# A change to a kernel

A Trainium2 kernel in raw Bass. Each change is traced through the code before it is run; then its result is given, and at the end why.

## The inputs

From the reference program:

~~~python
kernel_name = 'mk_xattn_ffn_d1_seqx_r4_7cbf67'
~~~

The reference program's inputs, by name, type and shape:

~~~text
x: float32 [32, 256, 256]
ctx_1024: float32 [32, 256, 256]
L0_xattn_Wq1: float32 [256, 512]
L0_xattn_Wk1: float32 [256, 512]
L0_xattn_Wv1: float32 [256, 512]
L0_xattn_Wq2: float32 [256, 512]
L0_xattn_Wk2: float32 [256, 512]
L0_xattn_Wv2: float32 [256, 512]
L0_xattn_alpha_attn: float32 []
L0_xattn_Wout: float32 [512, 256]
L0_xattn_bout: float32 [256]
L0_ffn_gate_w: float32 [16, 256]
L0_ffn_w1: float32 [16, 256, 128]
L0_ffn_w3: float32 [16, 256, 128]
L0_ffn_w2: float32 [16, 128, 256]
~~~

## The kernel

This version passes the check below. Parts that the changes do not touch are left out, as marked.

~~~python
import math
from contextlib import ExitStack
import concourse.bass as bass
from concourse import mybir
F32 = mybir.dt.float32
F32R = mybir.dt.float32r
U32 = mybir.dt.uint32
I32 = mybir.dt.int32
BF16 = mybir.dt.bfloat16
ALU = mybir.AluOpType
ACT = mybir.ActivationFunctionType
AX = mybir.AxisListType
P = 128
TOP_K = 4
EPS = 1e-5
HEAD_DIM = 64
# ... lines 17 to 19 left out
def flat(ap):
    names = " ".join("abcd"[:len(ap.shape) - 1])
    return ap.rearrange(f"p {names} -> p ({names})")
def spread(ap, axis, shape):
    return ap.unsqueeze(axis).to_broadcast(shape)
# ... lines 25 to 28 left out
def xattn_moe_kernel(nc, x, ctx, Wq1, Wk1, Wv1, Wq2, Wk2, Wv2, alpha_attn, Wout, bout,
                     gate_w, w1, w3, w2, out):
    B, S, D = x.shape
    INNER = Wq1.shape[1]
    E, _, I = w1.shape
    KT = D // P
    ST = S // P
    PAIRS = INNER // P
    STEPS = 2 * PAIRS
# ... lines 38 to 40 left out
    TOKENS = B * S
    TT = TOKENS // P
    GROUP = 2 * P
    REGION = TOKENS
    ROW = D + 4
    GROUPS = TOKENS * TOP_K // GROUP + E
    MOST = TOKENS // GROUP
# ... lines 48 to 54 stand in the diff
    assert math.frexp(SCALE)[0] == 0.5
    assert GROUPS % LOADS == 0 and GROUPS >= 3 * LOADS
    ROUTER_STEPS = 20
    x_rows = nc.dram_tensor("x_rows", [E * REGION + E * GROUP, ROW], F32, kind="Internal").ap()
    y_rows = nc.dram_tensor("y_rows", [DUMP + 2 * E * GROUP, D], F32, kind="Internal").ap()
    mid_rows = nc.dram_tensor("mid_rows", [TOKENS, D], F32, kind="Internal").ap()
    with ExitStack() as stack:
        def sb(name, shape, dt=F32, stack=stack):
            return stack.enter_context(nc.sbuf_tensor(name, shape, dt))
        def ps(name, shape, dt=F32, stack=stack):
            return stack.enter_context(nc.psum_tensor(name, shape, dt))
        def sem(name):
            return stack.enter_context(nc.semaphore(name))
# ... lines 68 to 72 left out
        ident = sb("ident", [P, P])
        before = sb("before", [P, P], BF16)
# ... lines 75 to 79 left out
        expert = sb("expert", [P, E])
        region = sb("region", [P, E])
        base = sb("base", [P, E])
        target = sb("target", [P, ST, TOP_K])
        table_row = sb("table_row", [1, 2, TC * P], I32)
        fills = sb("fills", [P, MOST])
        tri = sb("tri", [P, E, E])
# ... lines 87 to 92 stand in the diff
            qT = [[sb(f"qT{d}_{part}", [P, PAIRS, S], F32R, a) for part in ("hi", "lo")] for d in range(2)]
            kT = [[sb(f"kT{d}_{part}", [P, PAIRS, S], F32R, a) for part in ("hi", "lo")] for d in range(2)]
            val = [sb(f"val{d}", [P, ST, INNER], stack=a) for d in range(2)]
            rowsT = [[sb(f"rowsT{i}_{part}", [P, KT, S], F32R, a) for part in ("hi", "lo")] for i in range(2)]
# ... lines 97 to 101 left out
            x_mid = sb("x_mid", [P, ST, D], stack=a)
# ... lines 103 to 105 left out
            routed = sb("routed", [P, ST, TOP_K, ROW], stack=a)
# ... lines 107 to 133 left out
            full = small("full", [P, E])
# ... lines 135 to 140 left out
            table_f = small("table_f", [P, 2, FIRST])
        with ExitStack() as later:
            wgu_lo = sb("wgu_lo", [P, E, KT, 2, I], F32R, later)
# ... lines 144 to 154 stand in the diff
                past = plan("past", [P, E])
                pastn = plan("pastn", [P, E])
                tail = plan("tail", [P, E])
                usedn = plan("usedn", [P, E])
                texp = plan("texp", [P, 1])
                tstart = plan("tstart", [P, 1])
# ... lines 161 to 167 stand in the diff
            actT = [[sb(f"actT_hi{i}", [P, 2, P], F32R, later), sb(f"actT_lo{i}", [P, 2, P], F32R, later)]
                    for i in range(2)]
            y_out = [sb(f"y_out{i}", [P, 2, D], stack=later) for i in range(4)]
# ... lines 171 to 175 left out
        with ExitStack() as a:
            p_s = ps("p_s", [P, 4, 2 * S], stack=a)
            p_pt = ps("p_pt", [P, 2, 2 * S], stack=a)
            p_av = ps("p_av", [P, 2 * S], stack=a)
            p_x = ps("p_x", [P, 2 * S], stack=a)
        p_xt = ps("p_xt", [P, 2, 2, KT, P])
        p_gu = ps("p_gu", [P, 2, 2, 2 * I])
        p_at = ps("p_at", [P, 2, 512])
        p_y = ps("p_y", [P, 2, 2, D])
        sems = {}
        def new(*names):
            for n in names:
                sems[n] = sem(n)
            return [sems[n] for n in names] if len(names) > 1 else sems[names[0]]
        LATE_SLOTS = E // 2 + E // 4
        early_in = [sem(f"early_in{i}") for i in range(4)]
        middle_in = sem("middle_in")
        late_in = [sem(f"late_in{i}") for i in range(LATE_SLOTS)]
# ... lines 194 to 202 stand in the diff
        z_back = sem("z_back")
        out_stored = sem("out_stored")
        consts_set, al_set, early_hi, early_lo, middle_hi, late_lo, gate_t, gate_hi, gate_lo = new(
# ... lines 206 to 209 left out
        scores_done, nmx_set, exp_done, inv_set, normed_p = new(
# ... lines 211 to 213 left out
        stats_set, mv_set, ve_set, rstd_set, ln1_set, ln2_set, x_res_set = new(
            "stats_set", "mv_set", "ve_set", "rstd_set", "ln1_set", "ln2_set", "x_res_set")
        moe_t, moeT_hi, moeT_lo, logits_done, logits_read, router_step, router_exp, places_done, copies_set = new(
            "moe_t", "moeT_hi_set", "moeT_lo_set", "logits_done", "logits_read", "router_step", "router_exp",
            "places_done", "copies_set")
        plan_step = new("plan_step")
# ... lines 220 to 251 left out
        MIDDLE = len(middle)
        late = []
# ... lines 254 to 259 left out
        LATE = len(late)
        def arrived(pieces, slots, n):
            return 16 * sum(len(pieces[m][1]) for m in range(n % slots, n + 1, slots))
        def norm1(b):
            return 1 if isinstance(b, int) and b == 0 else 2 * b
        def norm2(b, cur):
            return 2 * b + 1 if cur else 2 * b
# ... lines 267 to 281 left out
        def stage_a(eng, body):
            body(-1, True, False, False, False)
            body(0, True, True, False, False)
            body(1, True, True, True, False)
            with eng.Fori(2, B - 1) as b:
                body(b, True, True, True, True)
            body(B - 1, False, True, True, True)
            body(B, False, False, True, True)
            body(B + 1, False, False, False, True)
        def stage_b(eng, body, before=0, after=3):
            for j in range(-before, LOADS):
                body(j, j % LOADS)
            with eng.Fori(1, GROUPS // LOADS - 1) as q:
                for r in range(LOADS):
                    body(LOADS * q + r, r)
            for j in range(GROUPS - LOADS, GROUPS + after):
                body(j, j % LOADS)
# ... lines 299 to 304 stand in the diff
            eng.dma_start(to[:, :, D:ROW].bitcast(I32), pad_target[:, n, :, :],
                          allow_slow_non_contiguous=True).then_inc(filled, 16)
        FILLED = 32 * E
        LAST_ROW = E * REGION + (E - 1) * GROUP
# ... lines 309 to 314 stand in the diff
            if isinstance(batches, int) and batches > B - 2:
                eng.wait_ge(last_sent, 16 * ST * TOP_K * (batches - (B - 2)))
        @block.sync
        def _(sp):
            sp.dma_start(rows[:, :, :], ctx_dram[0]).then_inc(ctx_landed, 16)
            sp.dma_start(gate_rows[:, :], gate_w).then_inc(const_in, 16)
            sp.dma_start(bias[:, :], bout.rearrange("(a n) -> a n", a=1).to_broadcast([P, D])).then_inc(const_in, 16)
            sp.dma_start(al[:, 0:1], alpha_attn.rearrange("(a n) -> a n", a=1).to_broadcast([P, 1])).then_inc(const_in, 16)
# ... lines 323 to 359 left out
            sp.wait_ge(proj_done, PROJS * B)
            for n in range(LATE):
                load_piece(late, n, late_in[n])
            rows_gone(sp, B - 2)
# ... lines 364 to 369 stand in the diff
            rows_gone(sp, B)
            sp.wait_ge(table_set, 1)
# ... lines 372 to 375 left out
            def next_group(q, r):
                wait_alone(sp, xg_t, LOADS * (q - 1) + r + 1)
                sp.wait_ge(y_sent[r % 4], 32 * (LOADS // 4 * (q - 1) + r // 4 + 1))
                load_group(LOADS * q + r, r)
            def load_z(b, landed):
                sp.dma_start(z[b][:, :, :], mid_dram[b]).then_inc(landed, 16)
            sp.wait_ge(mid_stored, 16 * B)
            for q in (1, 2):
                for r in range(LOADS):
                    next_group(q, r)
                    if LOADS * (q - 1) + r < Z_AHEAD:
                        load_z(LOADS * (q - 1) + r, z_back)
            with sp.Fori(3, GROUPS // LOADS) as q:
                for r in range(LOADS):
                    next_group(q, r)
            for i in range(4):
                sp.wait_ge(y_sent[i], 32 * (GROUPS // 4))
# ... lines 393 to 399 left out
        def _(pool):
# ... lines 401 to 404 left out
            pool.affine_select(out=ident[:, :], in_=ident[:, :], compare_op=ALU.not_equal, fill=1.0,
                               base=0, pattern=[[-1, P]], channel_multiplier=1).then_inc(consts_set, 1)
            pool.affine_select(out=before[:, :], in_=before[:, :], compare_op=ALU.is_gt, fill=0.0,
                               base=0, pattern=[[1, P]], channel_multiplier=-1).then_inc(consts_set, 1)
            pool.iota(pad_target[:, :, :, :], [[GROUP, 2 * E], [P, 2], [0, ROW - D]], base=DUMP, channel_multiplier=1).then_inc(consts_set, 1)
            pool.memset(mhalf[:, :], -0.5).then_inc(consts_set, 1)
            for t, pattern, start, mult in (
# ... lines 412 to 420 left out
                pool.iota(t, pattern, base=start, channel_multiplier=mult,
                          allow_small_or_imprecise_dtypes=True).then_inc(consts_set, 1)
            pool.wait_ge(const_in, 16 * N_CONST)
# ... lines 424 to 433 stand in the diff
                for h, t in [(h, t) for h in heads for t in range(ST)]:
                    g = 2 * h + t
                    pool.tensor_tensor(pr[:, h, t, :], pr[:, h, t, :], rc[:, g:g + 1].to_broadcast([P, S]),
# ... lines 437 to 455 stand in the diff
                if prev and not cur:
# ... lines 457 to 470 stand in the diff
                    normalise(b, 2)
                    normalise(b, 3)
# ... lines 473 to 487 left out
        def _(act):
# ... lines 489 to 520 left out
            def exps(b, u, tiles=range(4)):
                act.wait_ge(nmx_set, STEPS * b + u + 1)
                wait(act, pt_done, 2 * (STEPS * b + u - 1))
                wait(act, inv_set, STEPS * b + u - 1)
# ... lines 525 to 529 left out
            def iteration(b, nxt, cur, prev, old):
                pb = b - 1
# ... lines 532 to 538 stand in the diff
                    proj_evac(b, 1, flat(qT[0][0][:, 2:4, :]))
                    proj_evac(b, 3, flat(kT[1][0][:, 2:4, :]))
                    proj_evac(b, 8, flat(qT[1][0][:, 0:2, :]))
# ... lines 542 to 575 left out
                    exps(b, 4, (0, 1))
                if prev:
# ... lines 578 to 583 stand in the diff
                    middle_piece(b, 0, 5)
                if nxt:
                    proj_evac(b + 1, 2, flat(kT[1][0][:, 0:2, :]))
                    act.wait_ge(x_t, b + 2)
                    act.copy(flat(rowsT[1][0][:, :, :]), p_pt[:, 0, :]).then_inc(rowsT_hi, 1)
# ... lines 589 to 595 left out
                    middle_piece(b, 0, 8)
                if prev:
# ... lines 598 to 603 stand in the diff
                if cur:
                    probsT_out(b, 5)
                    exps(b, 7)
            def context_hi(b):
                act.wait_ge(ctx_t, b + 1)
# ... lines 609 to 619 stand in the diff
                    act.wait_ge(xg_t, j + 2)
                    wait(act, gu_done, j)
                    act.copy(flat(xgT[i][0][:, :, :, :]), flat(p_xt[:, i, :, :, :])).then_inc(xgT_hi, 1)
                if exists(j - 1):
                    i = (r + 1) % 2
                    act.wait_ge(gu_done, j)
                    wait(act, act_t, j - 2)
                    act.activation(gated[i][:, :, :], p_gu[:, i, :, 0:I], ACT.Tanh, scale=0.5).then_inc(tanh_done, 1)
                if exists(j - 3):
                    i = (r + 1) % 2
                    act.wait_ge(act_t, j - 2)
                    wait(act, down_done, j - 4)
                    act.copy(flat(actT[i][0][:, :, :]), p_at[:, i, 0:2 * P]).then_inc(actT_hi, 1)
                if exists(j - 5):
                    i, o = (r + 1) % 2, (r - 5) % 4
# ... lines 635 to 641 stand in the diff
            act.wait_ge(out_stored, 16 * B)
        @block.vector
        def _(dve):
            dve.wait_ge(al_set, 1)
            dve.tensor_scalar(alphas[:, 0:1], al[:, 1:2], 0.5, 0.5, ALU.mult, ALU.add).then_inc(al_set, 1)
            dve.tensor_scalar(alphas[:, 1:2], al[:, 1:2], -0.5, 0.5, ALU.mult, ALU.add).then_inc(al_set, 1)
# ... lines 648 to 655 left out
            def norm_stats(n, src):
                for t in range(ST):
                    last = dve.bn_stats(stats[:, t, :], src[:, t, :])
# ... lines 659 to 665 left out
            def norm_apply(n, src, dst, done):
                dve.wait_ge(rstd_set, n)
                for t in range(ST):
                    last = dve.tensor_scalar(dst(t), src[:, t, :], mv[:, t, 0:1], rstd[:, t:t + 1],
                                             ALU.subtract, ALU.mult)
                last.then_inc(done, 1)
            def late_pieces(first, end):
                for n in range(first, end):
                    dve.wait_ge(late_in[n], arrived(late, LATE_SLOTS, n))
                    slot, _, hi, lo = late[n]
                    dve.tensor_tensor(lo, slot, hi.bitcast(F32), ALU.subtract).then_inc(late_lo, 1)
# ... lines 677 to 714 left out
            def route(m):
# ... lines 716 to 718 left out
                dve.tensor_tensor(place[:, :, :], p_x[:, 64:64 + ST * E].rearrange("p (t e) -> p t e", t=ST),
                                  spread(base[:, :], 1, [P, ST, E]), ALU.add).then_inc(router_step, 1)
                dve.wait_ge(router_step, step + 14)
                dve.tensor_tensor(base[:, :], p_x[:, 96:96 + E], base[:, :], ALU.add).then_inc(router_step, 1)
                dve.tensor_tensor(onehot[:, :, :, :], onehot[:, :, :, :], spread(place[:, :, :], 2, TE),
                                  ALU.mult).then_inc(router_step, 1)
# ... lines 725 to 732 stand in the diff
            def row_max(b, u):
                dve.wait_ge(scores_done, STEPS * b + nth_scores(u))
                i = u % 2
                wait(dve, exp_done, 4 * (STEPS * b + u - 1))
                dve.tensor_reduce(nmx[i][:, :], p_s[:, 2 * i:2 * i + 2, :].rearrange("p h (t k) -> p (h t) k", t=ST),
                                  AX.X, ALU.max, negate=True).then_inc(nmx_set, 1)
            def normalise(b, u):
                i = u % 2
                dve.wait_ge(exp_done, 4 * (STEPS * b + u + 1))
                wait(dve, normed_p, 4 * (STEPS * b + u - 1))
                dve.reciprocal(inv[i][:, :], sums[i][:, :]).then_inc(inv_set, 1)
# ... lines 744 to 747 left out
            def early_rest(m):
                dve.wait_ge(early_hi, m + 1)
                slot, _, hi, lo, factor = early[m]
# ... lines 751 to 776 left out
            def first_rows():
# ... lines 778 to 786 left out
                dve.tensor_tensor(past_f[:, :, :], past_f[:, :, :], spread(full[:, :], 1, FE),
                                  ALU.mult).then_inc(first_step, 1)
                dve.tensor_tensor(used[:, :], used[:, :], full[:, :], ALU.min).then_inc(first_step, 1)
                dve.tensor_scalar(trow_f[:, :], table_f[:, 1, :], float(REGION), None, ALU.mult).then_inc(first_step, 1)
                dve.wait_ge(first_step, 13)
                dve.tensor_reduce(tstart_f[:, :], past_f[:, :, :], AX.X, ALU.add).then_inc(first_step, 1)
                dve.wait_ge(first_step, 14)
                dve.tensor_tensor(tstart_f[:, :], first_no[:, :], tstart_f[:, :], ALU.subtract).then_inc(first_step, 1)
# ... lines 795 to 807 stand in the diff
                    proj_rest(b, 7, half(kT[0], 1))
                if old:
# ... lines 810 to 816 left out
                if prev:
                    probsT_out(pb, STEPS - 2)
                if cur:
# ... lines 820 to 826 stand in the diff
                    normalise(b, 1)
                    proj_rest(b, 9, half(qT[1], 1))
                    row_max(b, 2)
                    probsT_out(b, 0)
                    row_max(b, 3)
# ... lines 832 to 838 stand in the diff
                    dve.tensor_tensor(flat(x_mid[:, :, :]), p_x[:, :], flat(x_res[:, :, :]),
# ... lines 840 to 849 stand in the diff
                if cur and not nxt:
                    first_counts()
# ... lines 852 to 863 left out
                if nxt:
                    dve.wait_ge(ctx_t, b + 2)
                    norm_apply(norm1(b + 1), x_in, lambda t: rows[:, t, :], ln1_set)
                if cur:
# ... lines 868 to 874 stand in the diff
                if cur:
                    row_max(b, 5)
                    normalise(b, 4)
                if nxt:
                    dve.wait_ge(rowsT_hi, 2 * b + 4)
                    dve.tensor_tensor(flat(rowsT[1][1][:, :, :]), p_pt[:, 0, :],
                                      flat(rowsT[1][0][:, :, :]).bitcast(F32), ALU.subtract).then_inc(rowsT_lo, 1)
# ... lines 882 to 888 stand in the diff
                    late_pieces(0, 1)
# ... lines 890 to 895 left out
                if prev:
                    router_top(pb)
                if nxt:
# ... lines 899 to 940 stand in the diff
                    dve.wait_ge(xgT_hi, j + 2)
                    dve.tensor_tensor(flat(xgT[i][1][:, :, :, :]), flat(p_xt[:, i, :, :, :]),
                                      flat(xgT[i][0][:, :, :, :]).bitcast(F32), ALU.subtract).then_inc(xgT_lo, 1)
                if exists(j - 1):
                    dve.wait_ge(tanh_done, j)
                    dve.scalar_tensor_tensor(gated[i][:, :, :], gated[i][:, :, :], 1.0, p_gu[:, i, :, 0:I],
                                             ALU.add, ALU.mult).then_inc(gate_step, 1)
                    dve.wait_ge(gate_step, j)
                    dve.tensor_tensor(gated[i][:, :, :], p_gu[:, i, :, I:2 * I], gated[i][:, :, :],
# ... lines 950 to 960 stand in the diff
                    dve.wait_ge(z_back, 16 * Z_AHEAD)
                for k in range(TOP_K):
                    for t in range(ST):
                        if k:
                            dve.wait_ge(z_step, ST * TOP_K * b + ST * k + t - 1)
                        dve.scalar_tensor_tensor(z[b][:, t, :], y_in[b % 4][:, t, k, :],
                                                 share[:, ST * b + t, k:k + 1], z[b][:, t, :],
                                                 ALU.mult, ALU.add).then_inc(z_step, 1)
        @block.tensor
        def _(pe):
            pe.wait_ge(consts_set, 17)
            pe.wait_ge(const_in, 16 * N_CONST)
            for k in range(KT):
                last = pe.transpose(p_x[:, k * E:(k + 1) * E], gate_rows[:, k * P:(k + 1) * P], ident[0:E, 0:E])
            last.then_inc(gate_t, 1)
            PASSES = ((0, 0), (0, 1), (1, 0))
            def transpose_rows(dst, src):
                for k in range(KT):
                    for t in range(ST):
                        mm = pe.transpose(dst[:, k * S + t * P:k * S + (t + 1) * P],
                                          src(t)[:, k * P:(k + 1) * P], ident[:, :])
                return mm
# ... lines 983 to 1063 left out
            def attend(b, u):
# ... lines 1065 to 1071 left out
                for k in range(ST):
                    for h in range(2):
                        r = HEAD_DIM * h
                        c = p * P + r
                        mm = pe.matmul(p_av[r:r + HEAD_DIM, 0:S], val[d][:, k, c:c + HEAD_DIM], probsT[u % 2][:, h, k, :],
# ... lines 1077 to 1079 left out
            def context_t(b):
# ... lines 1081 to 1085 left out
                transpose_rows(p_x, lambda t: rows[:, t, :]).then_inc(ctx_t, 1)
            def rows_t(b):
                pe.wait_ge(ln1_set, b + 1)
                wait(pe, pt_out_a, STEPS * (b - 1) + 4)
                transpose_rows(p_pt[:, 0, :], lambda t: rows[:, t, :]).then_inc(x_t, 1)
            def moe_rows_t(m, cur):
# ... lines 1092 to 1098 stand in the diff
                if part == 0 and old:
                    pe.wait_ge(router_step, ROUTER_STEPS * (b - 1) + 15)
                if isinstance(b, int) and b == 0:
                    pe.wait_ge(wout_in, 16)
                for t, c in OUT_PARTS[part]:
                    mm = pe.matmul(p_x[:, t * D:(t + 1) * D], attnT[:, c, t * P:(t + 1) * P], wout[:, c, :],
# ... lines 1105 to 1128 left out
            def iteration(b, nxt, cur, prev, old):
# ... lines 1130 to 1174 left out
                if cur:
# ... lines 1176 to 1178 left out
                    scores(b, 4)
                    scores(b, 5)
# ... lines 1181 to 1186 stand in the diff
                    project(b + 1, 2)
# ... lines 1188 to 1193 stand in the diff
                    else:
                        pe.wait_ge(attn_out, PAIRS * b + 1)
# ... lines 1196 to 1201 left out
                    if prev:
                        pe.wait_ge(router_step, ROUTER_STEPS * pb + 1)
                    probs_t(b, 4)
                if nxt:
                    project(b + 1, 6)
# ... lines 1207 to 1222 stand in the diff
                return pe.value_load(table_row[0:1, 1, bass.ds(j, 1)], min_val=0, max_val=E - 1)
            experts = {}
# ... lines 1225 to 1236 stand in the diff
                    pe.wait_ge(xg_in[(r + 2) % LOADS], xg_loads(j + 2, r + 2))
                    wait(pe, xgT_lo, j + 1)
                    for n in range(2):
                        for k in range(KT):
                            mm = pe.transpose(p_xt[:, i, n, k, :], xg[(r + 2) % LOADS][:, n, k * P:(k + 1) * P], ident[:, :])
                    mm.then_inc(xg_t, 1)
                if exists(j):
                    experts[r] = expert_of(j)
                    pe.wait_ge(xgT_lo, j + 1)
                    wait(pe, act_set, j - 1)
                    for n in range(2):
                        m = 0
                        for k in range(KT):
                            for h, a in PASSES:
                                mm = pe.matmul(p_gu[:, i, n, :], xgT[i][h][:, n, k, :],
                                               wgu[a][:, bass.ds(experts[r], 1), k, :, :].rearrange("p e g i -> p (e g i)"),
                                               start=(m == 0), stop=(m == 5))
                                m += 1
                    mm.then_inc(gu_done, 1)
# ... lines 1256 to 1261 stand in the diff
                if exists(j - 4):
                    pe.wait_ge(actT_lo, j - 3)
                    wait(pe, y_set, j - 5)
                    for n in range(2):
                        for m, (h, a) in enumerate(PASSES):
                            mm = pe.matmul(p_y[:, i, n, :], actT[i][h][:, n, :],
                                           wdn[a][:, bass.ds(experts[(r - 4) % LOADS], 1), :].rearrange("p e d -> p (e d)"),
                                           start=(m == 0), stop=(m == 2))
# ... lines 1270 to 1276 stand in the diff
def kernel(**inputs):
    import numpy as _np
# ... lines 1279 to 1292 left out
~~~

## The check

Each version is built for the chip and then run in the instruction-level simulator with its race detector on. The run must end, and the outputs must be finite and agree with the reference within bounds. A version can fail by a data race, a semaphore race, a deadlock, NaN or inf, wrong values, a read of memory that it has not written, or a refusal by the build. The simulator fills memory that was never written with NaN and refuses most reads of bytes that still belong to an earlier tile.

## Change 1, to the kernel above

~~~diff
--- before.py
+++ after.py
@@ -48,7 +48,7 @@
     DUMP = TOKENS * TOP_K
     PIECE = KT * INNER
     LOADS = 16
-    FIRST = LOADS // 2
+    FIRST = 3 * LOADS // 4
     Z_AHEAD = 24
     TC = -(-GROUPS // P)
     assert B > E + 2 and S == 2 * P and D == 2 * P and INNER == 4 * P and I == P and B >= 4 and B % 4 == 0
@@ -87,6 +87,8 @@
         group_no = sb("group_no", [P, 1])
         place_no = sb("place_no", [P, 1])
         used = sb("used", [P, E])
+        left = sb("left", [P, E])
+        counted = sb("counted", [P, E])
         first_row = sb("first_row", [1, 2, FIRST], I32)
         with ExitStack() as a:
             wp = [sb("wp_hi", [P, 6, KT, INNER], F32R, a), sb("wp_lo", [P, 6, KT, INNER], F32R, a)]
@@ -144,11 +146,13 @@
             wdn_lo = sb("wdn_lo", [P, E, D], F32R, later)
             wgu = [wgu_hi, wgu_lo]
             wdn = [wdn_hi, wdn_lo]
-            xg_more = [sb(f"xg{i}", [P, 2, ROW], stack=later) for i in range(LOADS // 2, LOADS)]
+            xg_more = sb("xg_more", [P, LOADS // 2, 2, ROW], stack=later)
+            assert LOADS - FIRST == 4 and ST * TOP_K == 8
+            routed_last = xg_more[:, FIRST - LOADS // 2:, :, :].rearrange("p (t a) b r -> p t (a b) r", t=ST)
             with ExitStack() as planning:
                 plan = lambda name, shape, dt=F32: sb(name, shape, dt, planning)
                 count = plan("count", [P, E])
-                over = plan("over", [P, E, MOST])
+                over = plan("over", [P, E, 3])
                 ngroups = plan("ngroups", [P, E])
                 trin = plan("trin", [P, E, E])
                 ends = plan("ends", [P, E])
@@ -161,7 +165,8 @@
                 table = plan("table", [P, 2, TC])
             z_first = [sb(f"z_ahead{i}", [P, ST, D], stack=later) for i in range(11)]
             sb("filler", [P, PAIRS * S * 8 + ST * INNER * 2 - LOADS // 2 * 2 * ROW - 11 * ST * D], stack=later)
-            xg = [sb(f"xg{i}", [P, 2, ROW], stack=later) for i in range(LOADS // 2)] + xg_more
+            xg = [sb(f"xg{i}", [P, 2, ROW], stack=later) for i in range(LOADS // 2)]
+            xg += [xg_more[:, i, :, :] for i in range(LOADS // 2)]
             xgT = [[sb(f"xgT_hi{i}", [P, 2, KT, P], F32R, later), sb(f"xgT_lo{i}", [P, 2, KT, P], F32R, later)]
                    for i in range(2)]
             gated = [sb(f"gated{i}", [P, 2, I], stack=later) for i in range(2)]
@@ -194,9 +199,10 @@
         wout_in = new("wout_in")
         const_in, x_landed, ctx_landed, mid_stored, rows_sent = new(
             "const_in", "x_landed", "ctx_landed", "mid_stored", "rows_sent")
-        pads_filled, table_t, table_set = new("pads_filled", "table_t", "table_set")
+        pads_filled, table_set = new("pads_filled", "table_set")
         last_sent, first_step, first_set = new("last_sent", "first_step", "first_set")
         spares_filled = new("spares_filled")
+        late_lo_down = new("late_lo_down")
         xg_in = [sem(f"xg_in{i}") for i in range(LOADS)]
         y_sent = [sem(f"y_sent{i}") for i in range(4)]
         y_back = [sem(f"y_back{i}") for i in range(4)]
@@ -299,6 +305,7 @@
         def exists(j):
             return not isinstance(j, int) or 0 <= j < GROUPS
         PLAN = 15
+        TABLE_AT = 5
         def fill_pad(eng, first, n, filled):
             to = x_rows[first:first + GROUP, :].rearrange("(n p) d -> p n d", p=P)
             eng.dma_start(to[:, :, 0:D], spread(bias[:, :], 1, [P, 2, D])).then_inc(filled, 16)
@@ -309,6 +316,8 @@
         def load_rows(eng, r, row):
             eng.dma_start(xg[r][:, :, 0:D + 1],
                           x_rows[bass.ds(row, GROUP), 0:D + 1].rearrange("(n p) d -> p n d", p=P)).then_inc(xg_in[r], 16)
+        def rows_to_send(m):
+            return routed_last if isinstance(m, int) and m == B - 1 else routed
         def rows_gone(eng, batches):
             wait(eng, rows_sent, 16 * ST * TOP_K * min(batches, B - 2) if isinstance(batches, int)
                  else 16 * ST * TOP_K * batches)
@@ -364,6 +373,8 @@
             sp.wait_ge(x_res_set, B)
             sp.wait_ge(first_set, 1)
             for r in range(FIRST):
+                if r == LOADS // 2:
+                    sp.wait_ge(scores_done, STEPS * B)
                 load_rows(sp, r, sp.value_load(first_row[0:1, 0, r:r + 1], min_val=0, max_val=LAST_ROW))
             iteration(B, False, True)
             sp.wait_ge(spares_filled, FILLED)
@@ -424,10 +435,10 @@
             def rsqrt(n):
                 pool.wait_ge(ve_set, n)
                 pool.tensor_tensor(rstd[:, :], ve[:, :], mhalf[:, :], ALU.pow).then_inc(rstd_set, 1)
-            def send(i, last):
+            def send(i, to_send, last):
                 t, k = i // TOP_K, i % TOP_K
                 pool.indirect_dma_start(x_rows, bass.IndirectOffsetOnAxis(ap=slot_i[:, t, k:k + 1], axis=0),
-                                        routed[:, t, k, :], None).then_inc(last_sent if last else rows_sent, 16)
+                                        to_send[:, t, k, :], None).then_inc(last_sent if last else rows_sent, 16)
             def normalise(b, u, heads=(0, 1)):
                 pool.wait_ge(inv_set, STEPS * b + u + 1)
                 pr, rc = probs[u % 2], inv[u % 2]
@@ -437,19 +448,20 @@
                                        ALU.mult).then_inc(normed_p, 1)
             def iteration(b, nxt, cur, prev, old):
                 last = isinstance(b, int) and b >= B
-                if prev:
-                    normalise(b - 1, STEPS - 1, (0,))
+                to_send = rows_to_send(b - 2)
+                if prev:
+                    normalise(b - 1, STEPS - 1, (0,) if cur else (0, 1))
                 if old:
                     pool.wait_ge(pads_filled, FILLED)
                     wait_alone(pool, router_step, ROUTER_STEPS * (b - 1))
                     wait_alone(pool, copies_set, b - 1)
                     for i in range(2):
-                        send(i, last)
-                if prev:
+                        send(i, to_send, last)
+                if prev and cur:
                     normalise(b - 1, STEPS - 1, (1,))
                 if old:
                     for i in range(2, 5):
-                        send(i, last)
+                        send(i, to_send, last)
                 if cur:
                     normalise(b, 0)
                     normalise(b, 1)
@@ -457,14 +469,20 @@
                     rsqrt(norm2(b, cur))
                 if old:
                     for i in range(5, 7):
-                        send(i, last)
+                        send(i, to_send, last)
                 if cur:
                     wait(pool, mid_set, b)
                     pool.wait_ge(x_landed, 16 * (b + 1))
                     pool.tensor_tensor(x_res[:, :, :], x_in[:, :, :], spread(bias[:, :], 1, [P, ST, D]),
                                        ALU.add).then_inc(x_res_set, 1)
                 if old:
-                    send(7, last)
+                    send(7, to_send, last)
+                if prev and not cur:
+                    pool.wait_ge(middle_hi, MIDDLE)
+                    for n in range(E // 2, E // 2 + 2):
+                        pool.wait_ge(late_in[n], arrived(late, LATE_SLOTS, n))
+                        slot, _, hi, lo = late[n]
+                        pool.tensor_tensor(lo, slot, hi.bitcast(F32), ALU.subtract).then_inc(late_lo_down, 1)
                 if prev and cur:
                     rsqrt(norm2(b, cur))
                 if cur:
@@ -532,7 +550,7 @@
                 if cur:
                     proj_evac(b, 0, flat(qT[0][0][:, 0:2, :]))
                     middle_piece(b, 1, 9)
-                if old:
+                if old and (prev or cur):
                     copies(b - 2, 0)
                     copies(b - 2, 1)
                 if cur:
@@ -578,6 +596,11 @@
                     act.wait_ge(moe_t, pb + 1)
                     wait(act, logits_done, pb)
                     act.copy(flat(moeT[0][:, :, :]), p_av[:, :]).then_inc(moeT_hi, 1)
+                if prev and not cur:
+                    act.wait_ge(mid_stored, 16 * B)
+                    group(-1, LOADS - 1)
+                    group(0, 0)
+                    copies(pb, 0)
                 if cur:
                     probsT_out(b, 3)
                     exps(b, 4, (2, 3))
@@ -598,6 +621,8 @@
                     act.wait_ge(logits_read, pb + 1)
                     wait(act, router_step, ROUTER_STEPS * pb)
                     act.activation(pexp[:, :, :], lexp[:, :, :], ACT.Exp).then_inc(router_exp, 1)
+                if prev and not cur:
+                    copies(pb, 1)
                 if nxt:
                     proj_evac(b + 1, 6, flat(kT[0][0][:, 0:2, :]))
                     proj_evac(b + 1, 7, flat(kT[0][0][:, 2:4, :]))
@@ -609,11 +634,10 @@
                 act.copy(flat(rowsT[0][0][:, :, :]), p_x[:, :]).then_inc(rowsT_hi, 1)
             def copies(m, t):
                 act.wait_ge(ln2_set, m + 1)
-                ins = act.copy(routed[:, t, 1:TOP_K, 0:D], spread(routed[:, t, 0, 0:D], 1, [P, TOP_K - 1, D]))
+                to_send = rows_to_send(m)
+                ins = act.copy(to_send[:, t, 1:TOP_K, 0:D], spread(to_send[:, t, 0, 0:D], 1, [P, TOP_K - 1, D]))
                 if t == ST - 1:
                     ins.then_inc(copies_set, 1)
-            stage_a(act, iteration)
-            act.wait_ge(mid_stored, 16 * B)
             def group(j, r):
                 if exists(j + 1):
                     i = (r + 1) % 2
@@ -635,7 +659,8 @@
                     act.wait_ge(down_done, j - 4)
                     wait(act, y_sent[o], 8 * (j - 5 - o))
                     act.copy(flat(y_out[o][:, :, :]), flat(p_y[:, i, :, :])).then_inc(y_set, 1)
-            stage_b(act, group, before=1, after=5)
+            stage_a(act, iteration)
+            stage_b(act, group, before=-1, after=5)
             for b in range(B):
                 act.wait_ge(z_step, ST * TOP_K * (b + 1))
                 act.dma_start(out_dram[b], z[b][:, :, :]).then_inc(out_stored, 16)
@@ -725,8 +750,10 @@
                 dve.wait_ge(router_step, step + 16)
                 dve.tensor_reduce(slotf[:, :, :], onehot[:, :, :, :], AX.X, ALU.add).then_inc(router_step, 1)
                 dve.wait_ge(router_step, step + 17)
+                if isinstance(m, int) and m == B - 1:
+                    rows_gone(dve, m)
                 dve.tensor_copy(slot_i[:, :, :], slotf[:, :, :]).then_inc(router_step, 1)
-                dve.tensor_copy(routed[:, :, :, D].bitcast(I32), target[:, :, :]).then_inc(router_step, 1)
+                dve.tensor_copy(rows_to_send(m)[:, :, :, D].bitcast(I32), target[:, :, :]).then_inc(router_step, 1)
                 dve.wait_ge(router_step, step + 19)
                 dve.tensor_scalar(target[:, :, :], target[:, :, :], float(S * TOP_K), None,
                                   ALU.add).then_inc(router_step, 1)
@@ -795,13 +822,18 @@
                 dve.wait_ge(first_step, 15)
                 dve.scalar_tensor_tensor(table_f[:, 0, :], tstart_f[:, :], float(GROUP), trow_f[:, :],
                                          ALU.mult, ALU.add).then_inc(first_step, 1)
-                dve.wait_ge(first_step, 16)
+                dve.tensor_tensor(left[:, :], full[:, :], used[:, :], ALU.subtract).then_inc(first_step, 1)
+                dve.scalar_tensor_tensor(counted[:, :], full[:, :], float(GROUP), region[:, :],
+                                         ALU.mult, ALU.add).then_inc(first_step, 1)
+                dve.wait_ge(first_step, 18)
                 dve.tensor_copy(first_row[:, :, :], table_f[0:1, :, :]).then_inc(first_set, 1)
             def iteration(b, nxt, cur, prev, old):
                 pb = b - 1
                 if old:
                     router_onehot(b - 2)
                     router_chosen(b - 2)
+                if old and not prev:
+                    group(0, 0)
                 if prev:
                     normalise(pb, STEPS - 1)
                 if cur:
@@ -820,7 +852,7 @@
                     row_max(b, 1)
                 if prev:
                     if not cur:
-                        late_pieces(1, 4)
+                        late_pieces(1, 2)
                     probsT_out(pb, STEPS - 1)
                 if cur:
                     normalise(b, 0)
@@ -832,7 +864,7 @@
                     normalise(b, 2)
                 if prev:
                     if not cur:
-                        late_pieces(4, 7)
+                        late_pieces(2, 6)
                     dve.wait_ge(outp_done, pb + 1)
                     dve.wait_ge(x_res_set, pb + 1)
                     wait(dve, mid_stored, 16 * pb)
@@ -840,10 +872,9 @@
                                       ALU.add).then_inc(mid_set, 1)
                     dve.wait_ge(mid_set, pb + 1)
                     norm_stats(norm2(b, cur), x_mid)
-                    if not cur:
-                        late_pieces(7, 8)
-                    rows_gone(dve, pb)
-                    norm_apply(norm2(b, cur), x_mid, lambda t: routed[:, t, 0, 0:D], ln2_set)
+                    if cur:
+                        rows_gone(dve, pb)
+                    norm_apply(norm2(b, cur), x_mid, lambda t: rows_to_send(pb)[:, t, 0, 0:D], ln2_set)
                 if cur:
                     probsT_out(b, 1)
                     normalise(b, 3)
@@ -868,7 +899,7 @@
                     probsT_out(b, 3)
                 if prev:
                     if not cur:
-                        late_pieces(8, 9)
+                        late_pieces(6, 7)
                     dve.wait_ge(moeT_hi, pb + 1)
                     dve.tensor_tensor(flat(moeT[1][:, :, :]), p_av[:, :],
                                       flat(moeT[0][:, :, :]).bitcast(F32), ALU.subtract).then_inc(moeT_lo, 1)
@@ -882,7 +913,8 @@
                     proj_rest(b + 1, 2, half(kT[1], 0))
                 if prev:
                     if not cur:
-                        late_pieces(9, 10)
+                        group(-1, LOADS - 1)
+                        late_pieces(7, 8)
                     read_logits(pb)
                 if cur and not nxt:
                     first_rows()
@@ -899,42 +931,42 @@
                     proj_rest(b + 1, 6, half(kT[0], 0))
                 if cur:
                     probsT_out(b, 5)
-            stage_a(dve, iteration)
             n_steps = [0]
             def planned(ins):
                 n_steps[0] += 1
                 ins.then_inc(plan_step, 1)
                 dve.wait_ge(plan_step, n_steps[0])
-            dve.wait_ge(router_step, ROUTER_STEPS * B)
-            planned(dve.scalar_tensor_tensor(count[:, :], base[:, :], float(1 - GROUP), region[:, :],
-                                             ALU.add, ALU.subtract))
-            planned(dve.tensor_tensor(over[:, :, :], spread(count[:, :], 2, [P, E, MOST]),
-                                      spread(fills[:, :], 1, [P, E, MOST]), ALU.is_gt))
-            dve.tensor_scalar(count[:, :], count[:, :], -1.0, 0.0, ALU.add, ALU.max)
-            planned(dve.tensor_reduce(ngroups[:, :], over[:, :, :], AX.X, ALU.add))
-            planned(dve.tensor_tensor(ngroups[:, :], ngroups[:, :], used[:, :], ALU.subtract))
-            planned(dve.tensor_tensor(trin[:, :, :], tri[:, :, :], spread(ngroups[:, :], 1, [P, E, E]), ALU.mult))
-            dve.tensor_tensor(count[:, :], count[:, :], region[:, :], ALU.add)
-            planned(dve.tensor_reduce(ends[:, :], trin[:, :, :], AX.X, ALU.add))
-            dve.tensor_scalar(tail[:, :], expert[:, :], place_no[:, 0:1], None, ALU.is_equal)
-            planned(dve.tensor_scalar(past[:, :], ends[:, :], group_no[:, 0:1], None, ALU.is_le))
-            planned(dve.tensor_reduce(texp[:, :], past[:, :], AX.X, ALU.add))
-            dve.tensor_tensor(tail[:, :], tail[:, :], count[:, :], ALU.mult)
-            dve.tensor_tensor(pastn[:, :], past[:, :], ngroups[:, :], ALU.mult)
-            planned(dve.tensor_scalar(usedn[:, :], expert[:, :], texp[:, 0:1], None, ALU.is_equal))
-            planned(dve.tensor_tensor(usedn[:, :], usedn[:, :], used[:, :], ALU.mult))
-            dve.tensor_tensor(pastn[:, :], usedn[:, :], pastn[:, :], ALU.subtract)
-            dve.tensor_copy(table[:, 1, 1:2], place_no[:, :])
-            planned(dve.tensor_scalar(table[:, 1, 0:1], texp[:, :], float(E - 1), None, ALU.min))
-            dve.tensor_reduce(table[:, 0, 1:2], tail[:, :], AX.X, ALU.add)
-            planned(dve.tensor_reduce(tstart[:, :], pastn[:, :], AX.X, ALU.add))
-            planned(dve.tensor_tensor(tstart[:, :], tstart[:, :], group_no[:, :], ALU.add))
-            dve.tensor_scalar(texp[:, :], texp[:, :], float(REGION), None, ALU.mult)
-            planned(dve.tensor_scalar(tstart[:, :], tstart[:, :], float(GROUP), None, ALU.mult))
-            planned(dve.tensor_tensor(table[:, 0, 0:1], tstart[:, :], texp[:, :], ALU.add))
-            assert n_steps[0] == PLAN
-            dve.wait_ge(table_t, 1)
-            dve.tensor_copy(flat(table_row[:, :, :]), p_x[0:1, 0:2 * TC * P]).then_inc(table_set, 1)
+            def plan_counts():
+                dve.wait_ge(router_step, ROUTER_STEPS * B)
+                planned(dve.scalar_tensor_tensor(count[:, :], base[:, :], float(1 - GROUP), counted[:, :],
+                                                 ALU.add, ALU.subtract))
+                planned(dve.tensor_tensor(over[:, :, :], spread(count[:, :], 2, [P, E, 3]),
+                                          spread(fills[:, 0:3], 1, [P, E, 3]), ALU.is_gt))
+                dve.tensor_scalar(tail[:, :], expert[:, :], place_no[:, 0:1], None, ALU.is_equal)
+                planned(dve.tensor_reduce(ngroups[:, :], over[:, :, :], AX.X, ALU.add))
+                planned(dve.tensor_tensor(ngroups[:, :], ngroups[:, :], left[:, :], ALU.add))
+            def plan_ends():
+                planned(dve.tensor_tensor(trin[:, :, :], tri[:, :, :], spread(ngroups[:, :], 1, [P, E, E]), ALU.mult))
+                dve.scalar_tensor_tensor(count[:, :], base[:, :], float(-GROUP), region[:, :], ALU.add, ALU.max)
+                planned(dve.tensor_reduce(ends[:, :], trin[:, :, :], AX.X, ALU.add))
+            def plan_experts():
+                planned(dve.tensor_scalar(past[:, :], ends[:, :], group_no[:, 0:1], None, ALU.is_le))
+                dve.tensor_tensor(tail[:, :], tail[:, :], count[:, :], ALU.mult)
+                planned(dve.tensor_reduce(texp[:, :], past[:, :], AX.X, ALU.add))
+                dve.tensor_tensor(pastn[:, :], past[:, :], ngroups[:, :], ALU.mult)
+                dve.tensor_copy(table[:, 1, 1:2], place_no[:, :])
+                planned(dve.tensor_scalar(usedn[:, :], expert[:, :], texp[:, 0:1], None, ALU.is_equal))
+                planned(dve.tensor_tensor(usedn[:, :], usedn[:, :], used[:, :], ALU.mult))
+                dve.tensor_reduce(table[:, 0, 1:2], tail[:, :], AX.X, ALU.add)
+                planned(dve.tensor_tensor(pastn[:, :], usedn[:, :], pastn[:, :], ALU.subtract))
+            def plan_rows():
+                planned(dve.tensor_reduce(tstart[:, :], pastn[:, :], AX.X, ALU.add))
+                dve.tensor_scalar(table[:, 1, 0:1], texp[:, :], float(E - 1), None, ALU.min)
+                planned(dve.tensor_tensor(tstart[:, :], tstart[:, :], group_no[:, :], ALU.add))
+                dve.tensor_scalar(texp[:, :], texp[:, :], float(REGION), None, ALU.mult)
+                planned(dve.tensor_scalar(tstart[:, :], tstart[:, :], float(GROUP), None, ALU.mult))
+                planned(dve.tensor_tensor(table[:, 0, 0:1], tstart[:, :], texp[:, :], ALU.add))
+                assert n_steps[0] == PLAN
             def group(j, r):
                 i = (r + 1) % 2
                 if exists(j + 1):
@@ -950,11 +982,23 @@
                                       ALU.mult).then_inc(act_set, 1)
                 if exists(j - 3):
                     dve.wait_ge(actT_hi, j - 2)
+                    if isinstance(j, int) and j in (TABLE_AT + 1, TABLE_AT + 2):
+                        v = j - TABLE_AT - 1
+                        dve.tensor_copy(table_row[:, v, :], p_at[0:1, i, 2 * P:2 * P + TC * P]).then_inc(table_set, 1)
                     dve.tensor_tensor(flat(actT[i][1][:, :, :]), p_at[:, i, 0:2 * P],
                                       flat(actT[i][0][:, :, :]).bitcast(F32), ALU.subtract).then_inc(actT_lo, 1)
-                if isinstance(j, int) and j in (-1, 0):
-                    late_pieces(LATE - 1 + j, LATE + j)
-            stage_b(dve, group, before=1, after=3)
+                if isinstance(j, int) and j == 1:
+                    late_pieces(LATE - 2, LATE - 1)
+                    plan_counts()
+                elif isinstance(j, int) and j == 2:
+                    late_pieces(LATE - 1, LATE)
+                    plan_ends()
+                elif isinstance(j, int) and j == 3:
+                    plan_experts()
+                elif isinstance(j, int) and j == 4:
+                    plan_rows()
+            stage_a(dve, iteration)
+            stage_b(dve, group, before=-1, after=3)
             for b in range(B):
                 dve.wait_ge(y_back[b % 4], 16 * (b // 4 + 1 + max(0, (b - Z_AHEAD) // 4 + 1)))
                 if b == 0:
@@ -1092,7 +1136,7 @@
                 pe.wait_ge(ln2_set, m + 1)
                 if cur:
                     pe.wait_ge(attn_out, PAIRS * (m + 1) + 1)
-                transpose_rows(p_av, lambda t: routed[:, t, 0, 0:D]).then_inc(moe_t, 1)
+                transpose_rows(p_av, lambda t: rows_to_send(m)[:, t, 0, 0:D]).then_inc(moe_t, 1)
             OUT_PARTS = ([(0, 0), (0, 1), (0, 2)], [(0, 3), (1, 0), (1, 1), (1, 2), (1, 3)])
             def out_project(b, part, old=True):
                 pe.wait_ge(attn_out, PAIRS * (b + 1) - 1 + part)
@@ -1181,6 +1225,9 @@
                     probs_half(b, 2, 1)
                 if prev:
                     moe_rows_t(pb, cur)
+                if prev and not cur:
+                    group(-2, LOADS - 2)
+                    group(-1, LOADS - 1)
                 if cur:
                     probs_t(b, 3)
                 if nxt:
@@ -1188,6 +1235,8 @@
                     rows_t(b + 1)
                 if prev:
                     logits(pb, cur)
+                if prev and not cur:
+                    group(0, 0)
                 if cur:
                     if prev:
                         pe.wait_ge(moeT_lo, b)
@@ -1207,16 +1256,6 @@
                     project(b + 1, 7)
                 if cur:
                     probs_t(b, 5)
-            stage_a(pe, iteration)
-            def transpose_table():
-                pe.wait_ge(plan_step, PLAN)
-                for v in range(2):
-                    for c in range(TC):
-                        mm = pe.transpose(p_x[0:1, (v * TC + c) * P:(v * TC + c + 1) * P], table[:, v, c:c + 1],
-                                          ident[:, :])
-                mm.then_inc(table_t, 1)
-            pe.wait_ge(middle_hi, MIDDLE)
-            pe.wait_ge(first_set, 1)
             def expert_of(j):
                 if isinstance(j, int) and j < FIRST:
                     return pe.value_load(first_row[0:1, 1, j:j + 1], min_val=0, max_val=E - 1)
@@ -1225,12 +1264,14 @@
             def group(j, r):
                 i = r % 2
                 if isinstance(j, int) and j == 0:
-                    transpose_table()
+                    pe.wait_ge(middle_hi, MIDDLE)
+                    pe.wait_ge(first_set, 1)
+                    pe.wait_ge(late_lo, E // 2)
+                elif isinstance(j, int) and j == 4:
                     pe.wait_ge(late_lo, LATE - 2)
-                elif isinstance(j, int) and j == 4:
-                    pe.wait_ge(late_lo, LATE)
+                    pe.wait_ge(late_lo_down, 2)
                 elif isinstance(j, int) and j == FIRST:
-                    pe.wait_ge(table_set, 1)
+                    pe.wait_ge(table_set, 2)
                 if exists(j - 4) and r < 4:
                     experts[(r - 4) % LOADS] = expert_of(j - 4)
                 if exists(j + 2):
@@ -1256,6 +1297,11 @@
                 if exists(j - 2):
                     pe.wait_ge(act_set, j - 1)
                     wait(pe, actT_lo, j - 3)
+                    if isinstance(j, int) and j in (TABLE_AT, TABLE_AT + 1):
+                        v = j - TABLE_AT
+                        pe.wait_ge(plan_step, PLAN)
+                        for c in range(TC):
+                            pe.transpose(p_at[0:1, i, (2 + c) * P:(3 + c) * P], table[:, v, c:c + 1], ident[:, :])
                     for n in range(2):
                         mm = pe.transpose(p_at[:, i, n * P:(n + 1) * P], gated[i][:, n, :], ident[:, :])
                     mm.then_inc(act_t, 1)
@@ -1270,7 +1316,8 @@
                     mm.then_inc(down_done, 1)
             def xg_loads(j, r):
                 return 16 // LOADS * (j - r % LOADS) + 16
-            stage_b(pe, group, before=2, after=4)
+            stage_a(pe, iteration)
+            stage_b(pe, group, before=-1, after=4)
 _INS = ['x', 'ctx_1024', 'L0_xattn_Wq1', 'L0_xattn_Wk1', 'L0_xattn_Wv1', 'L0_xattn_Wq2', 'L0_xattn_Wk2',
         'L0_xattn_Wv2', 'L0_xattn_alpha_attn', 'L0_xattn_Wout', 'L0_xattn_bout', 'L0_ffn_gate_w', 'L0_ffn_w1',
         'L0_ffn_w3', 'L0_ffn_w2']
~~~

### Trace

1. Hunks in order.
- `FIRST` goes from 8 to 12. `left` and `counted` are added.
- `xg_more` becomes one tensor with view `routed_last` (slots 12..15). `over` shrinks to 3 columns. `xg` is rebuilt from the views.
- `table_t` is dropped, `late_lo_down` added, `TABLE_AT = 5` added, and `rows_to_send` picks `routed_last` for batch B-1.
- SP waits `scores_done` before slot 8.
- Pool sends from `to_send`, reorders the last normalise, and makes two late low parts.
- ACT runs groups -1 and 0 and the last copies inside iteration B.
- DVE: `route` gains `rows_gone`, `first_rows` gains two ops, the late pieces are redistributed, group -1 moves into iteration B and group 0 into B+1. The plan is split over groups 1..4, and the table rows are copied at groups 6 and 7.
- PE runs groups -2..0 inside iteration B, and the table transposes go into `p_at` at groups 5 and 6. `stage_b` starts at 1.

2. Sizes. The filler expression is 8192 + 2048 - 4160 - 5632 = 448 floats, so `xg_more`, 11 `z_ahead` and the filler together fill the qT/kT/val span. That fits `wgu_lo` + `wdn_lo` = 768E = 12288 floats (both `wp` tensors), so E = 16. The fit also places `xg_more` at the start of qT. The two table columns fit B = 32, GROUPS = 144, TC = 2. Then `p_at` columns 2P + TC*P = 512 end exactly at the bank.

3. Does `over` with 3 columns lose groups? `first_counts` runs in iteration B-1, after `router_chosen(B-3)`. Two batches of 256 tokens remain, so an expert gains at most 512 rows. With a partial group of 255 that is floor(767/256) = 2 new full groups. `ngroups` = new full groups + (`full` - `used`), which equals total minus used. Three columns are enough. `count` as `(base - GROUP) max region` equals the old three-step form.

4. `first_step`: the old last wait was 16, two increments were added, and the wait is 18. `left` is read after the `used` min, which lies before the wait for 13. Consistent.

5. Slots 8..11 lie over qT. SP waits `scores_done, STEPS * B`, the last reads of qT by PE, and the writers of qT precede those reads. Closed by that wait.

6. `routed_last` is `xg_more[:, 4:]`, shape [P,4,2,ROW], regrouped as t = 2, (a b) = 4, which is contiguous. Batch B-1 writes D columns (DVE, ACT) and column D (route). `send` reads all ROW = D + 4, so who writes D+1..D+3? No printed line does, for this view or for `routed`. Those bytes did hold qT or kT values, so they need not be NaN, and `load_rows` reads only 0:D+1. Whether the tensor's ownership of these bytes is refused cannot be settled from the printed lines. The risk stays open.

7. `slot_i`: removing `rows_gone` before the last `norm_apply` would expose `slot_i` to the sends of B-2. `rows_gone(dve, m)` with m = B-1 stands before its copy and waits `last_sent` 128. That closes it.

8. Late pieces: DVE makes 0; 1; 2..5; 6; 7, giving 8 before `late_lo, E // 2`. Pool makes 8 and 9 (`late_lo_down` = 2). DVE makes 10 and 11 at j = 1, 2, reaching LATE - 2 = 10 if LATE = 12 as the slot count suggests. PE j = 4 waits for both. The numbers agree.

9. Deadlock around iteration B. PE group(-2) and (-1) need `xg_in[0]` and `xg_in[1]`. ACT group(-1) waits `xg_t` 1 and group(0) waits 2, both already issued by PE. DVE group(-1) waits `xgT_hi` 1. PE group(0) waits `xgT_lo` 1 and `late_lo` 8, and DVE does both without needing PE group(0). `mid_stored` follows `mid_set`, earlier on DVE. DVE group(0) in B+1 waits `xgT_hi` 2. No cycle. Then j = 10 on PE needs `xg_in[12]`, which SP loads after `table_set` 1 from DVE j = 6. No cycle either.

10. PSUM: `p_xt` and `p_gu` lie over `p_s`. The last probs are transposed before `moe_rows_t`, behind the `exp_done` chain. At j = 5 PE writes `p_at[.., 1, 256:512]`. DVE j = 6 reads it with i = 1 after `actT_hi` 4, which follows `act_t` 4 of PE j = 5. PE j = 7 waits `actT_lo` 4, signalled after the DVE copy. Matmuls complete in program order per the Trainium skill's TensorE page, so `act_t` covers the table transposes. ACT and DVE share the bank in turn, ordered by `actT_hi`. Clean.

11. Who else writes the bytes of `table`? The `planning` stack closes before `z_first`, so `z_ahead0` (512 floats) starts where `count` starts. Planning sizes: 16 + 48 + 16 + 256 + 5*16 = 416, then `texp`, `tstart` and `table` (4), all below 512 even with 32-byte padding. So `table` now lies in `z_ahead0`. With the old `over` (16*32 = 512) it lay in the next one.

12. When is `z_ahead0` written? SP waits `table_set, 1` (unchanged), does left-out lines, then `next_group(1, 0)` waits `xg_t` 1 and `y_sent[0]` 32, and `load_z(0, z_back)` follows. `y_sent[0]` = 32 follows ACT j = 5, which waits `down_done` 1 from PE j = 4.

13. Does `table_set` 1 cover all reads of `table`? It is raised by DVE j = 6 after v = 0. Its ancestors on PE in j = 5 are `act_t` 4, `gu_done` 6, `xg_t` 8 and `down_done` 2. The v = 1 transposes read `table[:, 1, c:c + 1]` in PE j = 6, whose next signal is `act_t` 5, used by DVE j = 7 for `table_set` 2. SP never waits for 2 in the printed lines. Formerly one `table_t` covered both halves before `table_set` 1.

14. Could another wait order it? The `y_sent` and `xg_t` thresholds are those of group 0. The next `next_group` calls come after `load_z(0)`. Lines 372-375 are unseen and unchanged. The list that maps `z[b]` to `z_first` is also left out; the name suggests `z[0]` is `z_ahead0`. In time PE j = 6 probably runs before the DMA lands, but nothing printed orders the two.

15. Other overlays (xgT and `gated` against router scratch, now written while batch B-1 is still being routed) depend on left-out allocations and stay undecided.

16. Weighing: counts, waits and shapes agree. The riskiest access is the z load into `z_ahead0` against PE's read of `table[:, 1]`, covered by `table_set` 2 but waited for only at 1. The unwritten tail of `routed_last` comes second, as it depends on bookkeeping. The forecast is a data race, with real doubt because the z list and four SP lines are not visible.

Verdict before the run: it fails with a data race (chance of passing: 45 in 100).

### Result

The version read memory that it had not written, or went out of bounds.

~~~text
RuntimeError: Attempt to read data for sbuf tensor xg_more (id: 100) accessed memory that's potentially conflicting with
  - qT1_hi (line 63, 
~~~

## Trying a fix

Step 6 left this open. `routed_last` starts at float 4 * 520 = 2080 of `xg_more`, inside `qT1_hi` (floats 2048 to 3071), and `send` reads its unwritten columns D+1..D+3. The message is cut after line 63. The tail needs a write before the last sends.

~~~diff
--- before.py
+++ after.py
@@ -753,4 +753,5 @@
                 if isinstance(m, int) and m == B - 1:
                     rows_gone(dve, m)
+                    dve.memset(routed_last[:, :, :, D + 1:ROW], 0.0)
                 dve.tensor_copy(slot_i[:, :, :], slotf[:, :, :]).then_inc(router_step, 1)
                 dve.tensor_copy(rows_to_send(m)[:, :, :, D].bitcast(I32), target[:, :, :]).then_inc(router_step, 1)
~~~

The memset gives every row of `routed_last` its last three columns, ahead of the `router_step` increments that Pool waits for before `send`, so the full ROW is written. No semaphore count moves and no other write touches those columns then. The main remaining risk is step 13: SP may load `z_ahead0` after `table_set` 1 while PE still reads `table[:, 1]`. Overlays set by left-out lines could also fail now that the run gets further. Chance of passing: 62 in 100.

The patched version failed with a data race.

~~~text
RaceCondition: Single-core race (core 0)
WRITE(z_ahead0) without proper synchronization with prior op READ(table) which is PE instruction #11186, but this WRITE is only synchronized with PE instructions through #11168. The current op is SDMA packets on HWDGE queue of SP (qSPDynamicHW) engines 0,1,2,3,4,5,6,7,8,9,10,11,12,13,14,15 (#227 on engine 0).
Prior Instruction I-7872 :  PE Matmult out=[dt.float32@p_at_set+384:[[1024, 1], [1, 128]]] in=[dt.float32@ident_set:[[128, 128], [1, 128]], dt.float32@table_set+3:[[4, 128], [1, 1]]] start_tensor_calc=True stop_tensor_calc=True is_transpose=True tile_size=(128, 32) tile_position=(0, 0) 
[cut]
~~~

### A second try, on top of the first

The first fault is gone, and one that it hid now shows, as step 13 feared. The printed part of the message names an SP DMA that writes `z_ahead0` against a PE transpose that reads `table_set+3`. With TC = 2 that is `table[:, 1, 1:2]`, sent to `p_at` at element 384, so it is the v = 1, c = 1 transpose of PE group 6. DVE raises `table_set` to 1 in group 6, after the v = 0 transposes of PE group 5 only. The change split the one `table_t` handshake into two, and moved `table` into the bytes of `z_ahead0`, but left SP's wait at 1. SP needs an order after `act_t` 5, which DVE group 7 turns into `table_set` 2. Raising the existing wait supplies it without a new semaphore.

~~~diff
--- before.py
+++ after.py
@@ -380,5 +380,5 @@
             sp.wait_ge(spares_filled, FILLED)
             rows_gone(sp, B)
-            sp.wait_ge(table_set, 1)
+            sp.wait_ge(table_set, 2)
             def load_group(j, r):
                 load_rows(sp, r, sp.value_load(table_row[0:1, 0, bass.ds(j, 1)], min_val=0, max_val=LAST_ROW))
~~~

PE group 6 issues its v = 1 transposes before the one that raises `act_t` to 5, and ACT's `actT_hi` 5 carries that to DVE's second `table_set` increment, so SP's `z_ahead0` load follows both reads. No deadlock is expected: groups through 7 use slots already loaded, and PE first needs slot 12 in group 10. DVE's planning reads precede the table transposes. A further race in left-out overlays is the main doubt. Chance of passing: 80 in 100.

The patched version passed the check.

The check passed, so both reports are gone. The patched version was not run on a chip. The patch cures the race: `table_set` 2 follows both reads of `table`. SP's code after that wait, not only the `z_ahead0` load, now waits for DVE group 7. The wait for 2 could stand just before the first `load_z` instead. No run tested the second edit without the memset.

## Why change 1 failed

The deciding rule of the first fault is the check's: most reads of bytes that still belong to an earlier tile are refused. The first message is cut before it names the reading instruction. That the sends are the reader is drawn from the code, and the run with the memset, which no longer gives that report, bears it out. In the passing kernel every send read `routed`, a separate tensor; what fills its tail is not printed. The memset really initialises the new tail, before the `router_step` increments that the sends wait for.

On a chip, likely only the checker objects: the stale floats go to `x_rows` columns that the printed `load_rows`, reading `0:D + 1`, never fetches.

The second fault falls under the rule against data races: a write must be ordered after every earlier read of its bytes, on whichever engine that read runs. A semaphore value covers only what precedes its increment. Before the change, `table_t` followed the transposes of both halves, and `table_set` 1 followed `table_t`, so SP's wait for 1 was enough.

The trace in hindsight. Step 6 found the exact bytes and then let go: "Whether the tensor's ownership of these bytes is refused cannot be settled from the printed lines." That is false. The check states that it refuses most reads of bytes that still belong to an earlier tile. Step 2 had already placed `xg_more` at the start of qT, and `send` printed the full-row read. Step 6 wrongly treated old finite contents as a possible excuse, and step 16 then ranked this read below the race.

The race of steps 12 to 14 was real, though the first run stopped before reporting it. The run with only the memset added reported it, and that settles the point step 14 left open.

To carry over. When a change moves a staging buffer onto bytes of an earlier tile, compare the columns written through the new name with the columns its DMA reads, padding included. A gap is refused by this check even if nobody uses the values. When one handshake becomes two increments, recheck the count in every wait that guards the reuse of the bytes.
